# A change to a kernel

A Trainium2 kernel in raw Bass. Each change is traced through the code before it is run; then its result is given, and at the end why.

## The inputs

From the reference program:

~~~python
kernel_name = 'mk_sandwich_d2_jaxref_r8_29ce76'
~~~

The reference program's inputs, by name, type and shape:

~~~text
L0_attn_x: float32 [2, 2048, 128]
L0_attn_Wxproj: float32 [96, 128]
L0_attn_Wdt: float32 [1, 64]
L0_attn_bdt: float32 [1]
L0_attn_Wxs: float32 [16, 128]
L0_attn_A_log: float32 [1, 16]
L0_attn_Wout: float32 [128, 16]
L0_attn_Dp: float32 [128]
L0_ffn_Wg: float32 [8, 128]
L0_ffn_W1: float32 [8, 256, 128]
L0_ffn_W2: float32 [8, 128, 256]
L0_ffn_W3: float32 [8, 256, 128]
L1_attn_gamma: float32 [128]
L1_attn_w_q: float32 [128, 128]
L1_attn_w_kv: float32 [128, 256]
L1_attn_w_out: float32 [128, 128]
L1_ffn_Wg: float32 [8, 128, 512]
L1_ffn_Wu: float32 [8, 128, 512]
L1_ffn_Wd: float32 [8, 512, 128]
L1_ffn_Wr: float32 [128, 8]
~~~

## The kernel

This version passes the check below. Parts that the changes do not touch are left out, as marked.

~~~python
from contextlib import ExitStack
import numpy as np
import concourse.bass as bass
from concourse import mybir
from concourse.bass import ds
F32 = mybir.dt.float32
U32 = mybir.dt.uint32
I32 = mybir.dt.int32
BF16 = mybir.dt.bfloat16
ALU = mybir.AluOpType
ACT = mybir.ActivationFunctionType
AX = mybir.AxisListType
P = 128
NB, L, D = 2, 2048, 128
T = NB * L // P
TB = T // NB
CH = 4
J = TB // CH
W = J * P
# ... lines 20 to 25 left out
GR = NB * CH
# ... lines 27 to 35 left out
NT = 2 * NB * L // P + E1 - 1
ROUNDS = 15
LEAD = 1
ROWS = D + E0
XG = 12
class Tally:
    def __init__(self, eng, sem):
        self.eng, self.sem, self.base, self.i, self.per, self.k = eng, sem, 0, 0, 0, 0
    def begin(self, i, per):
        self.i, self.per, self.k = i, per, 0
    def end(self, trips):
        assert self.k == self.per or trips == 1, (self.k, self.per)
        self.base += trips * self.k
        self.i, self.per, self.k = 0, 0, 0
    def mark(self, ins):
        ins.then_inc(self.sem, 1)
        self.k += 1
        return self.k
    def wait(self, k=None):
        self.eng.wait_ge(self.sem, LEAD + self.i * self.per + (self.base + (self.k if k is None else k)))
def program(nc, inp, outs):
    with ExitStack() as ctx:
        def sb(name, shape, dt=F32):
            return ctx.enter_context(nc.sbuf_tensor(name, shape, dt))
        leading = []
        def sem(name):
            leading.append(ctx.enter_context(nc.semaphore(name)))
            return leading[-1]
        def sw_sem(name):
            return ctx.enter_context(nc.semaphore(name))
# ... lines 66 to 73 stand in the diff
        X = sb("X", [P, NB, CH, W])
        ident = sb("ident", [P, P])
        mhalf = sb("mhalf", [P, 16])
        ones = sb("ones", [P, P])
        arena = sb("arena", [P, 14336])
        def part(at, n, dt=F32):
            v = arena[:, at:at + n]
            return v if dt == F32 else v.bitcast(dt)
# ... lines 82 to 84 left out
        az, ez, lz, rz, dz, dtt, abar, bx, hh, hc = (arena[0:32, k * W:(k + 1) * W] for k in range(10))
# ... lines 86 to 94 left out
        mv = sb("mv", [P, NB, J, 2])
        ve = sb("ve", [P, NB, J])
        rstd = sb("rstd", [P, NB, J])
        nmr = sb("nmr", [P, NB, J])
# ... lines 99 to 102 left out
        xnf = sb("xnf", [P, 2, 2 * W])
        xn = xnf[:, 0].rearrange("p (b j d) -> p b j d", b=NB, j=J)
        xnTA = part(10 * W, 2 * NB * W).rearrange("p (u b w) -> p u b w", u=2, b=NB)
        xnT = xnf[:, 1].rearrange("p (b w) -> p b w", b=NB)
# ... lines 107 to 113 stand in the diff
        wg0 = sb("wg0", [P, E0])
        zero = sb("zero", [P, 4, D])
        blk = sb("blk", [P, P])
        tri = sb("tri", [P, P])
# ... lines 118 to 128 left out
        qi = sb("qi", [P, 2, SEG], I32)
# ... lines 130 to 135 left out
        met = sb("met", [P, 4])
# ... lines 137 to 141 left out
        oneA = part(4096, 2 * T * P // 2, BF16).rearrange("p (u t n) -> p u t n", u=2, t=T)
        hotB = part(8192, T * 4).rearrange("p (t n) -> p t n", t=T)
        oneB = part(8192 + T * 4, 2 * T * 8 // 2, BF16).rearrange("p (u t n) -> p u t n", u=2, t=T)
        ex = part(8704, SEG)
        qT = part(0, T * P).rearrange("p (g w) -> p g w", g=GR)
        squares = part(4096, HD * W).rearrange("p (h w) -> p h w", h=HD)
        pairs = part(4096 + HD * W, W)
        outT = part(4096 + HD * W + W, 2 * W).rearrange("p (g w) -> p g w", g=2)
# ... lines 150 to 156 stand in the diff
        one_hi = part(T * P, 3 * T * NT, BF16).rearrange("p (c k t n) -> p c k t n", c=2, k=3, t=T)
        iota_tb = part(T * P + 3 * T * NT, P // 2, BF16)
        slot_b = part(T * P + 3 * T * NT + P // 2, 2 * T, BF16).rearrange("p (k c t) -> p k c t", k=2, c=2)
        choice_b = part(T * P + 3 * T * NT + P // 2 + 2 * T, T, BF16).rearrange("p (c t) -> p c t", c=2)
# ... lines 161 to 164 left out
        wgu = sb("wgu", [P, E1, 2 * H1])
        vx = small(0, J * VW).rearrange("p (k h e) -> p k h e", k=J, h=HD)
        kx = part(4096, J * HD * KF).rearrange("p (k h f) -> p k h f", k=J, h=HD)
        sums = part(9760, NB * 2 * NF).rearrange("p (b g f) -> p b g f", b=NB, g=2)
        sumsT = part(9760 + NB * 2 * NF, NB * 4 * P).rearrange("p (b r n) -> p b r n", b=NB, r=2)
# ... lines 170 to 181 left out
        shift2 = sb("shift2", [P, GR, J])
        rden = small(1024 + NB * 4 * P, 32).rearrange("p (k n) -> p k n", k=2)
        oT = sb("oT", [P, W])
        tri128 = sb("tri128", [P, P])
        iota_t = sb("iota_t", [P, P])
        slot_pad = sb("slot_pad", [P, NT])
        choice128 = sb("choice128", [P, 2, T])
        rev8 = sb("rev8", [P, E1])
        lg = part(13600, 256).rearrange("p (t e) -> p t e", t=T)
        oh = part(11264, 512).rearrange("p (c t e) -> p c t e", c=2, t=T)
        tmp = part(11776, 256).rearrange("p (t e) -> p t e", t=T)
        both = part(12032, 256).rearrange("p (e t) -> p e t", e=E1)
        scan = part(12288, 256).rearrange("p (e t) -> p e t", e=E1)
# ... lines 195 to 201 stand in the diff
        ftf = sb("ftf", [1, NT])
        fti = sb("fti", [1, NT], I32)
        sif = sb("sif", [P, NT])
        sidx1 = sb("sidx1", [P, NT], I32)
        gidx1 = sb("gidx1", [P, NT], I32)
        gcur = sb("gcur", [P, 4], I32)
        scur = sb("scur", [P, 4], I32)
        lstf = sb("lstf", [P, 4])
        idx = sb("idx", [P, E0, 4], I32)
# ... lines 211 to 214 left out
        xg = part(0, XG * ROWS).rearrange("p (k n) -> p k n", k=XG)
# ... lines 216 to 218 left out
        w2 = sb("w2", [P, E0, 2, D])
# ... lines 220 to 225 left out
        d_acc = [sem(f"d_sums_loaded_{u}") for u in range(2)]
# ... lines 227 to 261 left out
        q_rowst = [sem(f"q_rows_stored_{u}") for u in range(2)]
# ... lines 263 to 271 left out
        r_lists = sem("r_lists")
        f_xtps = sem("f_xt_in_psum")
        f_xt = sem("f_xt")
        f_gate = sem("f_gate_product")
        f_silu = sem("f_silu")
        f_gated = sem("f_gated")
        f_w = sem("f_tile_weights")
        f_y = sem("f_y")
# ... lines 280 to 290 stand in the diff
        f_weights = sem("f_weight_exp")
        d_scaled = sem("d_weights_scaled")
        c_zst = sw_sem("c_sums_cleared")
        c_cnt = sem("c_count")
# ... lines 295 to 306 left out
        f_x, F_X = c_xg[0:4], 16 * T // 8
# ... lines 308 to 325 left out
        s_x = [sem(f"x_loaded_{c}") for c in range(CH)]
# ... lines 327 to 356 left out
        a_rowst = sem("a_rows_stored")
        a_scst = sem("a_scores_stored")
        s_out = sem("out_stored")
# ... lines 360 to 362 left out
        def at_least(eng, signal, n):
            if n > 0:
                eng.wait_ge(signal, LEAD + n)
        def early(g, n):
            return isinstance(g.n, int) and g.n < n
# ... lines 368 to 373 left out
        def pipeline(eng, count, step, lead, lag, chain=None, per=0):
            def alone(s):
                if chain:
                    chain.begin(0, 0)
                step(lambda d: Tile(0, s + d) if 0 <= s + d < count else None)
                if chain:
                    chain.end(1)
            for s in range(-lead, 8):
                alone(s)
            trips = (count - 4) // 4 - 2
            with eng.Fori(0, trips) as i:
                if chain:
                    chain.begin(i, 4 * per)
                for k in range(8, 12):
                    step(lambda d: Tile(i, k + d))
                if chain:
                    chain.end(trips)
            for s in range(8 + 4 * trips, count + lag):
                alone(s)
# ... lines 393 to 399 left out
        def groups(eng, step, lead, lag, first, chain=None, per=0):
            def alone(s):
                if chain:
                    chain.begin(0, 0)
                step(lambda d: Group(0, s + d) if 0 <= s + d < GR else None)
                if chain:
                    chain.end(1)
            last = first + (GR - lead - first) // 2 * 2
            for s in range(-lead, first):
                alone(s)
            with eng.Fori(0, (last - first) // 2) as i:
                if chain:
                    chain.begin(i, 2 * per)
                for k in range(first, first + 2):
                    step(lambda d: Group(i, k + d))
                if chain:
                    chain.end((last - first) // 2)
            for s in range(last, GR + lag):
                alone(s)
# ... lines 419 to 429 stand in the diff
            tiles = dict(wqkv=wqkv, gamma=gamma, wo=wo, wr=wr, mask_head=mask_head, sums_of=sums_of, pairs_of=pairs_of,
                         one_row=one_row, form_main=form_main, form_rest=form_rest, form_pair=form_pair, form_one=form_one,
                         tri128=tri128, iota_t=iota_t,
                         slot_pad=slot_pad, choice128=choice128, rev8=rev8, blk=blk, tri=tri, bits=bits, low_bit=low_bit,
                         pcol=pcol, tile128=tile128, emask=emask)
            for c in range(CH):
                for b in range(NB):
                    sp.dma_start(Xv[:, c, b], x_d[c, :, b]).then_inc(s_x[c], 16)
            for name in LATER:
                sp.dma_start(tiles[name][:], inp[name]).then_inc(s_later, 16)
            for c in range(CH):
                for b in range(NB):
                    sp.wait_ge(a_x1n, LEAD + c * 2 + b + 1)
                    sp.dma_start(row_d[c, b, :, :, 0:D], row[:, b]).then_inc(a_rowst, 16)
                for b in range(NB):
                    sp.wait_ge(a_st, LEAD + c * 2 + b + 1)
                    for h in range(2):
                        q = 2 * (CH * b + c) + h
                        sp.dma_start(srch[q:P:16, :], sT[:, b, h * SEG:(h + 1) * SEG]).then_inc(a_scst, 16)
            sp.wait_ge(a_rowst, LEAD + 32 * CH)
            sp.wait_ge(a_scst, LEAD + SCORES * CH)
            sp.dma_start(wgu[:], inp["wgu"]).then_inc(s_w1, 16)
            sp.dma_start(w13[:], inp["w13"]).then_inc(s_w0, 16)
            sp.dma_start(w2[:], inp["w2"]).then_inc(s_w0, 16)
            sp.wait_ge(c_wtok, LEAD + 1)
            sp.dma_start(x1row_dram.rearrange("(t p) d -> p t d", p=P)[:, :, D:ROWS], wtok[:]).then_inc(c_wst, 16)
            for k in range(4):
                sp.wait_ge(c_acc[k], 16 * E0)
            sum_l = sum_dram.rearrange("(g j p) d -> g p j d", j=J, p=P)
            def load_sums(at):
                g = at(0)
                if g:
                    if not early(g, 2):
                        sp.wait_ge(d_x2, LEAD + g.n - 1)
                    sp.dma_start(acc[:, g.b], sum_l[ds(g.place, 1)].rearrange("o p j d -> (o p) j d")).then_inc(d_acc[g.b], 16)
# ... lines 465 to 471 stand in the diff
                    sp.wait_ge(q_row, LEAD + g.n + 1)
# ... lines 473 to 496 stand in the diff
            nc.gpsimd.memset(mhalf[:], -0.5)
            nc.gpsimd.memset(ones[:], 1.0)
            nc.gpsimd.memset(carry[:], 0.0).then_inc(s_fill, 1)
            pool.wait_ge(s_fill, LEAD + 1)
# ... lines 501 to 505 left out
            def factors(c):
                for b in range(NB):
                    if c + 2 < CH:
                        pool.wait_ge(a_var, LEAD + (c + 2) * 2 + b + 1)
                        nc.gpsimd.tensor_tensor(rstdx[:, b], vex[:, b], mhalf[:, 0:J], ALU.pow).then_inc(a_rstd, 1)
                for var, done in ((a_yvar, a_yrstd), (a_x1var, a_x1rstd)):
                    for b in range(NB):
                        if c >= 0:
                            pool.wait_ge(var, LEAD + c * 2 + b + 1)
                            nc.gpsimd.tensor_tensor(rstd[:, b], ve[:, b], mhalf[:, 0:J], ALU.pow).then_inc(done, 1)
# ... lines 516 to 519 left out
            pc = Tally(pool, s_pch)
            def pool_gate(n):
                pc.wait()
# ... lines 523 to 533 left out
            def add0(e):
# ... lines 535 to 537 left out
                for k in range(4):
                    n = 4 * e + k
                    pool.wait_ge(c_yw, LEAD + n + 1)
                    nc.gpsimd.indirect_dma_start(sum_dram, bass.IndirectOffsetOnAxis(ap=idx[:, e, k:k + 1].bitcast(U32),
                                                                                     axis=0),
                                                 yw[:, n % 8], None, compute_op=ALU.add).then_inc(c_acc[k], 16)
# ... lines 544 to 549 left out
            def power(u, wait, n, done, count=J):
                pool.wait_ge(wait, LEAD + n)
                nc.gpsimd.tensor_tensor(rstd[:, u], ve[:, u], mhalf[:, 0:J], ALU.pow).then_inc(done, 1)
            def key_pass(at):
                g = at(1)
                if g:
                    if not early(g, 2):
                        pool.wait_ge(d_xn, LEAD + g.n - 1)
                    power(g.b, d_fvar, g.n + 1, d_frstd)
                    power(g.b, d_xvar, g.n + 1, d_xrstd)
            groups(pool, key_pass, 1, 0, 2)
            def query_pass(at):
                k = at(-2)
                if k:
                    if not early(k, 2):
                        pool.wait_ge(q_row, LEAD + k.n - 1)
                    power(k.b, q_yvar, k.n + 1, q_yrstd)
                    power(k.b, q_xvar, k.n + 1, q_xrstd)
            each_group(query_pass, 2)
# ... lines 569 to 596 stand in the diff
            tiles = dict(wa=wa, wxp=wxp, wdt=wdt, bdt=bdt, alog=negA, wout=wout, dp=dp, ident=ident, wg0=wg0)
            for name in CON:
                act.dma_start(tiles[name][:], inp[name]).then_inc(s_const, 16)
            for each in leading[2 * opening // 3:opening]:
# ... lines 601 to 604 left out
            ch.begin(0, 0)
            def map_a(c):
                if 0 <= c + 1 < CH:
                    act.wait_ge(a_dt, LEAD + c + 2)
                    at_least(act, a_hc, c + 1)
                    nc.scalar.activation(abar[:], dz[:], ACT.Exp).then_inc(a_bar, 1)
                for b in range(NB):
                    if c >= 0:
                        act.wait_ge(a_ynmr, LEAD + c * 2 + b + 1)
                        for j in range(J):
                            last = nc.scalar.activation(yn[:, b, j], bank[3 + b][:, j * P:(j + 1) * P], ACT.Identity,
                                                        bias=nmr[:, b, j:j + 1], scale=rstd[:, b, j:j + 1])
                        last.then_inc(a_yn, 1)
                for b in range(NB):
                    if c + 2 < CH:
                        act.wait_ge(a_xnmr, LEAD + (c + 2) * 2 + b + 1)
                        at_least(act, a_xt_ps, (c + 1) * 2 + b + 1)
                        for j in range(J):
                            last = nc.scalar.activation(xn[:, b, j], Xv[:, c + 2, b, j], ACT.Identity,
                                                        bias=nmrx[:, b, j:j + 1], scale=rstdx[:, b, j:j + 1])
                        last.then_inc(a_xn, 1)
                for b in range(NB):
                    if c + 2 < CH:
                        act.wait_ge(a_xt_ps, LEAD + (c + 2) * 2 + b + 1)
                        at_least(act, a_y, (c + 1) * 2)
                        nc.scalar.activation(xnTA[:, c % 2, b], bank[b][:], ACT.Copy).then_inc(a_xt, 1)
                if c + 2 < CH:
# ... lines 632 to 639 left out
                    nc.scalar.activation(lz[:], ez[:], ACT.Ln, bias=ones[0:32, 0:1]).then_inc(a_lz, 1)
                for b in range(NB):
                    if c >= 0:
                        act.wait_ge(a_x1t_ps, LEAD + c * 2 + b + 1)
                        at_least(act, a_st_ps, c * 2)
                        nc.scalar.activation(x1T[:, b], bank[5 + b][:], ACT.Copy).then_inc(a_x1t, 1)
                for b in range(NB):
                    if c >= 0:
                        act.wait_ge(a_st_ps, LEAD + c * 2 + b + 1)
                        at_least(act, a_scst, SCORES * c)
                        nc.scalar.activation(sT[:, b], bank[b][0:E0, :], ACT.Copy).then_inc(a_st, 1)
# ... lines 651 to 653 left out
            nc.scalar.activation(base[:, 2:3], bank[4][:, 0:1], ACT.Copy, scale=-1.0).then_inc(c_ex, 1)
            act.wait_ge(c_ex, LEAD + 1)
            nc.scalar.activation(ex[:], srch[:], ACT.Exp, bias=base[:, 2:3]).then_inc(c_ex, 1)
            def move0(at):
                n, m, o = at(1), at(0), at(-1)
                if n:
# ... lines 660 to 662 left out
                    nc.scalar.activation(xgT[:, n.pair], bank[0][:, 0:P], ACT.Copy).then_inc(c_xt, 1)
                if m:
                    act.wait_ge(c_h, LEAD + m.n + 1)
                    nc.scalar.activation(sg[:, m.pair], bank[2 + m.pair][:, 0:H0], ACT.Silu).then_inc(c_sg, 1)
                if o:
# ... lines 668 to 670 left out
                    nc.scalar.activation(gT[:, o.pair], bank[4 + o.pair][:, 0:H0], ACT.Copy).then_inc(c_gt, 1)
            straight(T, move0, 1, 1)
            def normalise(out, src, b):
                for j in range(J):
                    last = nc.scalar.activation(out(j), src(j), ACT.Identity, bias=nmr[:, b, j:j + 1], scale=rstd[:, b, j:j + 1])
                return last
# ... lines 677 to 679 left out
            def key_pass(at):
                g, m = at(1), at(0)
                def evict(j):
                    if m:
# ... lines 684 to 687 left out
                        nc.scalar.activation(kx[:, j, :, P + 1 + HALF:], qkv[:, P:NKV].rearrange("p (h n) -> p h n", h=HD),
                                             ACT.Copy).then_inc(d_kv, 1)
                        nc.scalar.activation(vx[:, j, :, 1:], qkv[:, 0:P].rearrange("p (h e) -> p h e", h=HD),
                                             ACT.Copy).then_inc(d_kv, 1)
# ... lines 692 to 694 left out
                if m:
                    act.wait_ge(d_qt, LEAD + m.n + 1)
                    nc.scalar.activation(qT[:, ds(m.place, 1)].rearrange("p o w -> p (o w)"), bank[7][:],
                                         ACT.Copy).then_inc(q_t, 1)
                evict(3)
                if g:
# ... lines 701 to 703 left out
                    normalise(lambda j: xn[:, g.b, j], tokens(g), g.b).then_inc(d_xn, 1)
# ... lines 705 to 707 left out
                    nc.scalar.activation(xnT[:, g.b], bank[0][:], ACT.Copy).then_inc(d_xt, 1)
            groups(act, key_pass, 1, 0, 2)
            def query_pass(at):
# ... lines 711 to 714 left out
                if m:
                    act.wait_ge(q_otps, LEAD + m.n + 1)
                    nc.scalar.activation(oT[:], bank[6][:], ACT.Copy).then_inc(q_ot, 1)
# ... lines 718 to 720 left out
                if l:
                    act.wait_ge(q_out, LEAD + 2 * l.n + 1)
                    nc.scalar.activation(outT[:, 0], bank[3][:], ACT.Copy).then_inc(q_num, 1)
                if k:
                    act.wait_ge(q_rtps, LEAD + k.n + 1)
                    nc.scalar.activation(x1T[:, 0], bank[6][:], ACT.Copy).then_inc(q_rt, 1)
                if n:
# ... lines 728 to 730 left out
                    nc.scalar.activation(pairs[:], bank[RISE[0]][:], ACT.Square, bias=one_row[:, 0:1]).then_inc(q_sq, 1)
            each_group(query_pass, 3)
            act.wait_ge(r_choices, LEAD + 2)
            nc.scalar.activation(top[:, 1], top[:, 1], ACT.Exp).then_inc(f_weights, 1)
            for q, (c, t) in enumerate(QUARTERS):
                act.wait_ge(r_one_hots, LEAD + 2 * q + 1)
                nc.scalar.activation(one_hi[:, c, 1, t].rearrange("p t n -> p (t n)"),
                                     one_hi[:, c, 0, t].rearrange("p t n -> p (t n)"), ACT.Copy,
                                     scale=pcol[:, 0:1]).then_inc(r_places, 1)
            act.wait_ge(s_w1, LEAD + 32)
            act.wait_ge(r_lists, LEAD + 1)
            def move(at):
                k, m = at(2), at(0)
                if k:
                    act.wait_ge(f_xtps, LEAD + k.n + 1)
                    if not early(k, 4):
                        act.wait_ge(f_up, LEAD + k.n - 3)
                    nc.scalar.activation(xrT[:, k.ring], bank[(0, 7)[k.pair]][:, 0:D], ACT.Copy).then_inc(f_xt, 1)
                if m:
                    act.wait_ge(f_gate, LEAD + m.n + 1)
                    nc.scalar.activation(sgl[:, m.pair], bank[1 + m.pair][:], ACT.Silu).then_inc(f_silu, 1)
                if k:
                    e = act.value_load(fti[0:1, ds(k.n, 1)], min_val=0, max_val=E1 - 1)
                    if not early(k, 2):
                        act.wait_ge(f_up, LEAD + k.n - 1)
# ... lines 756 to 773 stand in the diff
            def stats(src, b, mean_var, out, ready):
                nc.vector.memset(gate[:], 0.0)
                for j in range(J):
                    last = nc.vector.bn_stats(st[:, b, j], src(j))
# ... lines 778 to 784 left out
                nc.vector.tensor_scalar(out[:, b], mean_var[:, b, :, 1], EPS, None, ALU.add).then_inc(ready, 1)
            ch.begin(0, 0)
            def first_stats(c):
                for b in range(NB):
                    dve.wait_ge(s_x[c], LEAD + 32)
                    at_least(dve, a_xn, (c - 1) * 2 + b + 1)
                    stats(lambda j: Xv[:, c, b, j], b, mvx, vex, a_var)
            dve.wait_ge(s_out, LEAD + 0)
# ... lines 793 to 802 left out
            def vector_a(c):
# ... lines 804 to 841 left out
                if c >= 0:
                    for b in range(NB):
                        dve.wait_ge(a_yn, LEAD + c * 2 + b + 1)
                        xc = Xv[:, c, b]
# ... lines 846 to 867 left out
            dve.wait_ge(a_scst, LEAD + SCORES * CH)
            count(step[:], cntb[:, 0:1], hit).then_inc(c_cnt, 1)
            nc.vector.tensor_reduce(cg[:, 3:4], srch[:], AX.X, ALU.max).then_inc(c_mx, 1)
# ... lines 871 to 918 left out
            nc.vector.tensor_tensor_scan(rank[:], onesW[:], sel[:], 0.0, ALU.mult, ALU.add).then_inc(c_post, 1)
# ... lines 920 to 924 left out
            nc.vector.scalar_tensor_tensor(slots[:], rank[:], base[:, 3:4], sel[:], ALU.add, ALU.mult).then_inc(c_q, 1)
# ... lines 926 to 969 left out
            def gated0(at):
                m, o = at(0), at(-2)
                if m:
# ... lines 973 to 975 left out
                    nc.vector.tensor_tensor(gg[:, m.pair], sg[:, m.pair], bank[2 + m.pair][:, H0:], ALU.mult).then_inc(c_gg, 1)
                if o:
                    dve.wait_ge(c_y, LEAD + o.n + 1)
                    dve.wait_ge(c_xg[o.n % 8], 16 * (o.n // 8) + 16)
                    if not early(o, 8):
                        dve.wait_ge(c_acc[o.ring], 16 * (o.lap - 1))
                    nc.vector.tensor_scalar(yw[:, o.n % 8], bank[6 + o.pair][:, 0:D],
                                            xg[:, o.n % XG, D + o.lap:D + o.lap + 1], None, ALU.mult).then_inc(c_yw, 1)
# ... lines 984 to 990 left out
            def stats1(src, u, ready):
                nc.vector.memset(gate[:], 0.0)
                for j in range(J):
                    last = nc.vector.bn_stats(st[:, u, j], src(j))
                ch.mark(last)
                ch.wait()
                nc.vector.memset(gate[:], 0.0)
                for j in range(J):
                    last = nc.vector.bn_aggr(mv[:, u, j], st[:, u, j])
                ch.mark(last)
                ch.wait()
                last = nc.vector.tensor_scalar(ve[:, u], mv[:, u, :, 1], EPS, None, ALU.add)
                if ready is not None:
                    last.then_inc(ready, 1)
                else:
                    ch.mark(last)
                    ch.wait()
# ... lines 1008 to 1011 left out
            xl = X[:].rearrange("p b c (j d) -> p (b c) j d", j=J)
# ... lines 1013 to 1018 left out
            def key_pass(at):
# ... lines 1020 to 1033 left out
                if g:
                    dve.wait_ge(d_acc[g.b], LEAD + 16 * g.trip + 16)
                    stats1(lambda j: acc[:, g.b, j], g.b, d_fvar)
                key_products(l, 3)
                if g:
# ... lines 1039 to 1041 left out
                    for j in range(J):
                        xc = xl[:, ds(g.place, 1), j].rearrange("p o d -> p (o d)")
# ... lines 1044 to 1070 left out
            def query_pass(at):
# ... lines 1072 to 1088 left out
                if m:
                    dve.wait_ge(q_yrstd, LEAD + m.n + 1)
                    for j in range(J):
                        xc = xl[:, m.place, j]
# ... lines 1093 to 1108 left out
                if m:
                    dve.wait_ge(q_xrstd, LEAD + m.n + 1)
                    if not early(m, 2):
                        dve.wait_ge(q_rtps, LEAD + m.n - 1)
                        dve.wait_ge(q_rowst[m.b], LEAD + 16 * m.trip)
                    for j in range(J):
                        last = nc.vector.tensor_scalar(row[:, m.b, j], xl[:, m.place, j], mv[:, m.b, j, 0:1],
                                                       rstd[:, m.b, j:j + 1], ALU.subtract, ALU.mult)
                    last.then_inc(q_row, 1)
            each_group(query_pass, 3)
            ch.end(1)
            dve.wait_ge(q_lgc, LEAD + NB * CH)
            ch.begin(0, 0)
            def do(ins):
                ch.mark(ins)
                ch.wait()
            rv = rev8[:].unsqueeze(1).to_broadcast([P, T, E1])
            for c in range(2):
                do(nc.vector.tensor_reduce(top[:, c], lg[:], AX.X, ALU.max))
                do(nc.vector.tensor_tensor(tmp[:], lg[:], top[:, c].unsqueeze(2).to_broadcast([P, T, E1]), ALU.is_equal))
                do(nc.vector.tensor_tensor(tmp[:], tmp[:], rv, ALU.mult))
                do(nc.vector.tensor_reduce(slot[:, 0], tmp[:], AX.X, ALU.max))
                do(nc.vector.tensor_tensor(oh[:, c], rv, slot[:, 0].unsqueeze(2).to_broadcast([P, T, E1]), ALU.is_equal))
                if c == 0:
                    do(nc.vector.scalar_tensor_tensor(lg[:], oh[:, 0], -3e38, lg[:], ALU.mult, ALU.add))
            nc.vector.tensor_tensor(both[:].rearrange("p e t -> p t e"), oh[:, 0], oh[:, 1], ALU.add).then_inc(r_choices, 1)
# ... lines 1135 to 1140 stand in the diff
            ends = scan[:, :, T - 1]
            nc.vector.memset(off[:, 0, 0:1], 0.0)
            do(nc.vector.tensor_copy(off[:, 0, 1:E1], ends[:, 0:E1 - 1]))
            do(nc.vector.tensor_tensor(off[:, 1], ends, off[:, 0], ALU.subtract))
            do(nc.vector.tensor_scalar(offi[:], off[:, 1], float(P - 1), None, ALU.add))
            do(nc.vector.tensor_scalar(offi[:], offi[:], 7, None, ALU.arith_shift_right))
            do(nc.vector.tensor_copy(off[:, 1], offi[:]))
            do(nc.vector.tensor_tensor_scan(off[:, 2], onesW[:, 0:E1], off[:, 1], 0.0, ALU.mult, ALU.add))
            do(nc.vector.tensor_tensor(off[:, 3], off[:, 2], off[:, 1], ALU.subtract))
            do(nc.vector.scalar_tensor_tensor(off[:, 3], off[:, 3], float(P), off[:, 0], ALU.mult, ALU.subtract))
            do(nc.vector.tensor_tensor(scan[:].rearrange(f2), scan[:].rearrange(f2), bank[2][:, 0:256], ALU.subtract))
            do(nc.vector.tensor_tensor(scan[:].rearrange(f2), scan[:].rearrange(f2), bank[1][:, 0:256], ALU.add))
            do(nc.vector.tensor_tensor(scan[:], scan[:], off[:, 3].unsqueeze(2).to_broadcast([P, E1, T]), ALU.add))
            for c in range(2):
                do(nc.vector.tensor_tensor(tmp[:], oh[:, c], scan[:].rearrange("p e t -> p t e"), ALU.mult))
                do(nc.vector.tensor_reduce(slot[:, c], tmp[:], AX.X, ALU.add))
            do(nc.vector.tensor_copy(sloti[:, 0], slot[:]))
            do(nc.vector.tensor_scalar(sloti[:, 1], sloti[:, 0], P - 1, None, ALU.bitwise_and))
            do(nc.vector.tensor_scalar(sloti[:, 0], sloti[:, 0], 7, None, ALU.arith_shift_right))
            do(nc.vector.tensor_copy(slot_b[:], sloti[:]))
            do(nc.vector.tensor_tensor(ftile[:], iota_t[0:1, 0:NT].unsqueeze(2).to_broadcast([1, NT, E1]),
                                       off[0:1, 2].unsqueeze(1).to_broadcast([1, NT, E1]), ALU.is_ge))
            do(nc.vector.tensor_reduce(ftf[:], ftile[:], AX.X, ALU.add))
            nc.vector.tensor_scalar(fti[:], ftf[:], float(E1 - 1), None, ALU.min).then_inc(r_lists, 1)
            ch.end(1)
# ... lines 1166 to 1169 left out
            for q, (c, t) in enumerate(QUARTERS):
                nc.vector.tensor_tensor(one_hi[:, c, 0, t], across(slot_b[:, 0, c, t], NT), along(iota_tb[:, 0:NT]),
# ... lines 1172 to 1174 left out
                nc.vector.tensor_tensor(one_hi[:, c, 2, t], one_hi[:, c, 0, t], across(choice_b[:, c, t], NT),
                                        ALU.mult).then_inc(r_one_hots, 1)
            dve.wait_ge(r_added, LEAD + 1)
            ch.begin(0, 0)
            do(nc.vector.tensor_tensor(sif[:], bank[3][:, 0:NT], slot_pad[:], ALU.mult))
# ... lines 1180 to 1194 stand in the diff
                    if not early(m, 2):
                        dve.wait_ge(f_y, LEAD + m.n - 1)
                    nc.vector.tensor_tensor(gl[:, m.pair], sgl[:, m.pair], bank[3 + m.pair][:], ALU.mult).then_inc(f_gated, 1)
                if o:
# ... lines 1199 to 1232 stand in the diff
                pe.sem_inc(each, LEAD)
            pe.wait_ge(s_const, LEAD + 16 * len(CON))
            nc.tensor.matmul(bank[7][:, 0:NS], wxp[:], wdt[:], start=True, stop=True).then_inc(s_wdt, 1)
            pe.wait_ge(s_wa, LEAD + 1)
            def products_a(c):
                def outputs(b):
                    if 0 <= c + 1 < CH:
                        pe.wait_ge(a_hc, LEAD + c + 2)
                        at_least(pe, a_yn, (c + 1) * 2)
# ... lines 1242 to 1246 left out
                for b in range(NB):
                    if c + 2 < CH:
                        pe.wait_ge(a_xn, LEAD + (c + 2) * 2 + b + 1)
                        at_least(pe, a_st, c * 2)
# ... lines 1251 to 1283 left out
            nc.tensor.transpose(bank[3][0:1, 0:P], cg[:, 3:4], ident[:]).then_inc(c_mxps, 1)
# ... lines 1285 to 1314 left out
            def experts0(at):
                n, m, o, l = at(1), at(0), at(-1), at(-2)
                if n:
# ... lines 1318 to 1320 left out
                    nc.tensor.transpose(bank[0][:, 0:P], xg[:, n.n % XG, 0:D], ident[:]).then_inc(c_xtps, 1)
# ... lines 1322 to 1414 left out
            def query_pass(at):
# ... lines 1416 to 1490 left out
                if n:
                    pe.wait_ge(q_sq, LEAD + 9 * n.n + 5)
                    nc.tensor.matmul(bank[RISE[0]][:], pairs_of[:], qT[:, n.place], start=True, stop=True).then_inc(q_z, 1)
            each_group(query_pass, 3)
# ... lines 1495 to 1498 left out
            for q, (c, t) in enumerate(QUARTERS):
                pe.wait_ge(r_places, LEAD + q + 1)
                pe.wait_ge(r_one_hots, LEAD + 2 * q + 2)
                for n in range(t.start, t.stop):
                    last = nc.tensor.matmul(bank[3][:, 0:3 * NT].rearrange("p (k n) -> p k n", k=3), one_lo[:, c, n],
# ... lines 1504 to 1507 left out
            pe.wait_ge(r_lists, LEAD + 2)
            def experts(at):
                n, m, o = at(2), at(0), at(-1)
                if n:
# ... lines 1512 to 1518 stand in the diff
                    if not early(m, 2):
                        pe.wait_ge(f_gated, LEAD + m.n - 1)
                    for first, done in ((1, f_gate), (3, f_up)):
                        for h in range(4):
                            at_ = (H1 if first == 3 else 0) + h * P
                            last = nc.tensor.matmul(bank[first + m.pair][:, h * P:(h + 1) * P], wnow[:, m.pair, at_:at_ + P],
                                                    xrT[:, m.ring], start=True, stop=True)
                        last.then_inc(done, 1)
                if o:
                    e = pe.value_load(fti[0:1, ds(o.n, 1)], min_val=0, max_val=E1 - 1)
                    pe.wait_ge(f_gated, LEAD + o.n + 1)
                    if not early(o, 2):
                        pe.wait_ge(f_yr, LEAD + o.n - 1)
                    for h in range(4):
                        last = nc.tensor.matmul(bank[5 + o.pair][:, 0:D], gl[:, o.pair, h * P:(h + 1) * P],
# ... lines 1534 to 1539 stand in the diff
    g = {k: np.asarray(v) for k, v in inputs.items()}
    wxp = g["L0_attn_Wxproj"]
    wa = np.zeros((D, NB, P), np.float32)
    for b in range(NB):
        for q, w in ((1, wxp[64:64 + NS]), (2, wxp[64 + NS:]), (3, g["L0_attn_Wxs"])):
            wa[:, b, 32 * q + NS * b:32 * q + NS * (b + 1)] = w.T
    wout = np.zeros((32, NB, D), np.float32)
# ... lines 1547 to 1549 left out
    wk = wkv[:, :D].reshape(D, HD, DH)
    wqkv = np.concatenate([wkv[:, D:], np.concatenate([wk, wk[:, :, :HALF]], axis=2).reshape(D, HD * KW),
# ... lines 1552 to 1637 left out
~~~

## The check

Each version is built for the chip and then run in the instruction-level simulator with its race detector on. The run must end, and the outputs must be finite and agree with the reference within bounds. A version can fail by a data race, a semaphore race, a deadlock, NaN or inf, wrong values, a read of memory that it has not written, or a refusal by the build. The simulator fills memory that was never written with NaN and refuses most reads of bytes that still belong to an earlier tile.

## Change 1, to the kernel above

~~~diff
--- before.py
+++ after.py
@@ -66,8 +66,8 @@
         bank = [ctx.enter_context(nc.psum_tensor(f"bank{i}", [P, 512], F32)) for i in range(8)]
         x1row_dram = nc.dram_tensor("x1row_dram", [T * P, ROWS], F32, kind="Internal").ap()
         sum_dram = nc.dram_tensor("sum_dram", [T * P, D], F32, kind="Internal").ap()
-        x3row_dram = nc.dram_tensor("x3row_dram", [T * P, D], F32, kind="Internal").ap()
-        y_dram = nc.dram_tensor("y_dram", [2 * T * P + NT * P, D], F32, kind="Internal").ap()
+        x3row_dram = nc.dram_tensor("x3row_dram", [T * P, D + 2], F32, kind="Internal").ap()
+        y_dram = nc.dram_tensor("y_dram", [2 * T * P + NT * P + W, D], F32, kind="Internal").ap()
         CON = ("wa", "wxp", "wdt", "bdt", "alog", "wout", "dp", "ident", "wg0")
         LATER = ("blk", "tri", "bits", "low_bit", "pcol", "tile128", "emask", "wqkv", "gamma", "wo", "wr",
                  "sums_of", "pairs_of", "one_row", "form_main", "form_rest", "form_pair", "form_one", "mask_head", "tri128", "iota_t", "slot_pad", "choice128", "rev8")
@@ -107,7 +107,6 @@
         carry = sb("carry", [32, 1])
         gate = sb("gate", [P, 1])
         yn = sb("yn", [P, NB, J, P])
-        fin = xnf[:].rearrange("p u (c j d) -> p u c j d", c=2, j=J)
         row = sb("row", [P, NB, J, D])
         x1T = sb("x1T", [P, NB, W])
         sT = sb("sT", [E0, NB, W])
@@ -150,7 +149,7 @@
         sgl = part(0, 2 * H1).rearrange("p (u n) -> p u n", u=2)
         gl = part(1024, 2 * H1).rearrange("p (u n) -> p u n", u=2)
         wnow = small(0, 4 * H1).rearrange("p (u n) -> p u n", u=2)
-        xr = part(3072, 4 * D).rearrange("p (u n) -> p u n", u=4)
+        xr = part(3072, 4 * (D + 2)).rearrange("p (u n) -> p u n", u=4)
         xrT = part(2048, 4 * D).rearrange("p (u n) -> p u n", u=4)
         yr = part(3840, 4 * D).rearrange("p (u n) -> p u n", u=4)
         one_lo = part(0, T * P, BF16).rearrange("p (c t n) -> p c t n", c=2, t=T)
@@ -195,7 +194,12 @@
         off = sb("off", [P, 4, E1])
         offi = sb("offi", [P, E1], I32)
         top = sb("top", [P, 2, T])
-        wts = sb("wts", [P, 2, T])
+        wts = sb("wts", [P, T, 2])
+        wrow = sb("wrow", [P, 4])
+        is_of = sb("is_of", [P, 2, NT])
+        sidx0 = sb("sidx0", [P, NT], I32)
+        place_bits = sb("place_bits", [P, 2, NT], I32)
+        ysum = wgu[:].rearrange("p n (c w) -> p n c w", c=2)
         slot = sb("slot", [P, 2, T])
         sloti = sb("sloti", [P, 2, 2, T], I32)
         ftile = sb("ftile", [1, NT, E1])
@@ -280,11 +284,12 @@
         f_yr = sem("f_y_copied")
         f_st = [sw_sem(f"f_rows_stored_{q}") for q in range(4)]
         f_up = sem("f_up_product")
-        g_y = [sem(f"g_results_loaded_{u}") for u in range(2)]
-        g_first = sem("g_first_weighted")
-        g_sum = sem("g_sum")
+        f_wa = sem("f_slot_weights_of_first_choices")
+        f_wt = sem("f_slot_weights")
+        f_wst = sem("f_weights_stored")
+        g_sum = sem("g_sum_in_psum")
+        g_x = sem("g_x_added")
         g_nmr = sem("g_shift")
-        g_yn = sem("g_normalised")
         g_var = sem("g_var")
         g_rstd = sem("g_rstd")
         g_out = sem("g_out")
@@ -419,11 +424,13 @@
         def each_group(step, lag):
             for s in range(GR + lag):
                 step(lambda d: Group(0, s + d) if 0 <= s + d < GR else None)
+        SCORES = 16 * 2 * NB
+        g_y = [(s_x[c], 16 * NB) for c in range(CH)] + [(a_rowst, 16 * NB * CH), (a_scst, SCORES * CH),
+                                                        (d_acc[0], 16 * CH), (d_acc[1], 16 * CH)]
         block = ctx.enter_context(nc.Block())
         x_d = inp["x"].rearrange("(b c j p) d -> c p b j d", b=NB, c=CH, j=J, p=P)
         row_d = x1row_dram.rearrange("(b c j p) d -> c b p j d", b=NB, c=CH, j=J, p=P)
         sum_d = sum_dram.rearrange("(b c j p) d -> c p b j d", b=NB, c=CH, j=J, p=P)
-        SCORES = 16 * 2 * NB
         Xv = X[:, :, :, :].rearrange("p b c (j d) -> p c b j d", j=J)
         @block.sync
         def _(sp):
@@ -465,7 +472,7 @@
                     if early(g, 2) and g.b:
                         sp.dma_start(wd, inp["wd"]).then_inc(s_w1, 16)
             groups(sp, load_sums, 0, 0, 2)
-            row3_d = x3row_dram.rearrange("(g j p) d -> g p j d", j=J, p=P)
+            row3_d = x3row_dram.rearrange("(g j p) d -> g p j d", j=J, p=P)[:, :, :, 0:D]
             def store_rows(at):
                 g = at(0)
                 if g:
@@ -473,24 +480,24 @@
                     sp.dma_start(row3_d[ds(g.place, 1)].rearrange("o p j d -> (o p) j d"),
                                  row[:, g.b]).then_inc(q_rowst[g.b], 16)
             groups(sp, store_rows, 0, 0, 0)
+            sp.wait_ge(f_weights, LEAD + 2)
+            for u in range(2):
+                sp.wait_ge(q_rowst[u], LEAD + 16 * CH)
+            sp.dma_start(x3row_dram.rearrange("(t p) d -> p t d", p=P)[:, :, D:], wts[:]).then_inc(f_wst, 16)
             for q in range(4):
                 sp.wait_ge(f_st[q], 16 * ((NT - q + 3) // 4))
-            y_l = y_dram[0:2 * T * P, :].rearrange("(c g j p) d -> g p c j d", c=2, j=J, p=P)
+            y_l = y_dram[0:2 * T * P, :].rearrange("(c g p j) d -> g p c (j d)", c=2, j=J, p=P)
             out_l = outs[0].rearrange("(g j p) d -> g p j d", j=J, p=P)
             x_l = X[:].rearrange("p b c (j d) -> p (b c) j d", j=J)
-            def results(at):
-                g, l = at(2), at(-1)
-                if g:
-                    if not early(g, 2):
-                        sp.wait_ge(g_sum, LEAD + g.n - 1)
-                    for c in range(2):
-                        sp.dma_start(fin[:, g.b, c], y_l[ds(g.place, 1), :, c].rearrange("o p j d -> (o p) j d")).then_inc(
-                            g_y[g.b], 16)
-                if l:
-                    sp.wait_ge(g_out, LEAD + l.n + 1)
-                    sp.dma_start(out_l[ds(l.place, 1)].rearrange("o p j d -> (o p) j d"),
-                                 x_l[:, ds(l.place, 1)].rearrange("p o j d -> p (o j) d")).then_inc(s_out, 16)
-            groups(sp, results, 2, 1, 2)
+            def load_results(at):
+                g = at(0)
+                sp.dma_start(ysum[:, g.n], y_l[g.place]).then_inc(g_y[g.n][0], 16)
+            each_group(load_results, 0)
+            def store_results(at):
+                g = at(0)
+                sp.wait_ge(g_out, LEAD + g.n + 1)
+                sp.dma_start(out_l[g.place], x_l[:, g.place]).then_inc(s_out, 16)
+            each_group(store_results, 0)
             sp.wait_ge(s_out, LEAD + 16 * NB * CH)
         @block.gpsimd
         def _(pool):
@@ -569,28 +576,35 @@
             pool.wait_ge(r_lists, LEAD + 2)
             for u in range(2):
                 pool.wait_ge(q_rowst[u], LEAD + 16 * CH)
+            pool.wait_ge(f_wst, LEAD + 16)
             def route(at):
                 n = at(3)
                 if n:
                     if not early(n, 4):
                         pool.wait_ge(f_xtps, LEAD + n.n - 3)
+                        pool.wait_ge(f_wt, LEAD + n.n - 3)
                     nc.gpsimd.indirect_dma_start(xr[:, n.ring], None, x3row_dram,
                                                  bass.IndirectOffsetOnAxis(ap=gidx1[:, n.n:n.n + 1].bitcast(U32), axis=0)
                                                  ).then_inc(f_x[n.ring], 16)
                 o = at(-3)
                 if o:
                     pool.wait_ge(f_yr, LEAD + o.n + 1)
+                    if early(o, 1):
+                        pool.wait_ge(r_lists, LEAD + 3)
                     nc.gpsimd.indirect_dma_start(y_dram, bass.IndirectOffsetOnAxis(ap=sidx1[:, o.n:o.n + 1].bitcast(U32),
                                                                                    axis=0),
                                                  yr[:, o.ring], None).then_inc(f_st[o.ring], 16)
             straight(NT, route, 3, 3)
             def last_factor(at):
                 g = at(0)
-                if g:
-                    if not early(g, 2):
-                        pool.wait_ge(g_yn, LEAD + g.n - 1)
-                    power(g.b, g_var, g.n + 1, g_rstd)
-            groups(pool, last_factor, 0, 0, 2)
+                at_least(pool, g_x, g.n - 1)
+                power(g.b, g_var, g.n + 1, g_rstd)
+                pool.wait_ge(g_rstd, LEAD + g.n + 1)
+                at_least(pool, g_out, g.n - 1)
+                pc.mark(nc.gpsimd.tensor_tensor(nmr[:, g.b], mv[:, g.b, :, 0], rstd[:, g.b], ALU.mult))
+                pc.wait()
+                nc.gpsimd.tensor_tensor(nmr[:, g.b], shift2[:, g.place], nmr[:, g.b], ALU.subtract).then_inc(g_nmr, 1)
+            each_group(last_factor, 0)
         @block.scalar
         def _(act):
             ch = Tally(act, s_actch)
@@ -756,18 +770,16 @@
                     nc.scalar.activation(wnow[:, k.pair], wgu[:, ds(e, 1)].rearrange("p o n -> p (o n)"),
                                          ACT.Copy).then_inc(f_w, 1)
             pipeline(act, NT, move, 2, 0)
+            x_l = X[:].rearrange("p b c (j d) -> p (b c) j d", j=J)
             def finish(at):
-                n, m = at(1), at(0)
-                if n:
-                    act.wait_ge(g_y[n.b], LEAD + 32 * n.trip + 32)
-                    for j in range(J):
-                        last = nc.scalar.activation(fin[:, n.b, 0, j], fin[:, n.b, 0, j], ACT.Copy,
-                                                    scale=wts[:, 0, ds(J * n.place + j, 1)])
-                    last.then_inc(g_first, 1)
-                if m:
-                    act.wait_ge(g_nmr, LEAD + m.n + 1)
-                    normalise(lambda j: yn[:, m.b, j], lambda j: yn[:, m.b, j], m.b).then_inc(g_yn, 1)
-            groups(act, finish, 1, 0, 2)
+                g = at(0)
+                act.wait_ge(g_x, LEAD + g.n + 1)
+                act.wait_ge(g_nmr, LEAD + g.n + 1)
+                for j in range(J):
+                    last = nc.scalar.activation(x_l[:, g.place, j], x_l[:, g.place, j], ACT.Identity,
+                                                bias=nmr[:, g.b, j:j + 1])
+                last.then_inc(g_out, 1)
+            each_group(finish, 0)
         @block.vector
         def _(dve):
             ch = Tally(dve, s_dvech)
@@ -1135,6 +1147,11 @@
             nc.vector.tensor_tensor(top[:, 1], top[:, 1], top[:, 0], ALU.subtract).then_inc(r_choices, 1)
             nc.vector.tensor_copy(iota_tb[:], iota_t[:])
             nc.vector.tensor_copy(choice_b[:], choice128[:])
+            dve.wait_ge(f_weights, LEAD + 1)
+            w_of = wts[:].rearrange("p t c -> p c t")
+            do(nc.vector.tensor_scalar(w_of[:, 0], top[:, 1], 1.0, None, ALU.add))
+            do(nc.vector.reciprocal(w_of[:, 0], w_of[:, 0]))
+            nc.vector.tensor_tensor(w_of[:, 1], w_of[:, 0], top[:, 1], ALU.mult).then_inc(f_weights, 1)
             dve.wait_ge(r_counts, LEAD + 2)
             f2 = "p e t -> p (e t)"
             do(nc.vector.tensor_tensor_scan(scan[:].rearrange(f2), onesW[:], bank[2][:, 0:256], 0.0, ALU.mult, ALU.add))
@@ -1180,15 +1197,18 @@
             do(nc.vector.tensor_tensor(sif[:], slot_pad[:], sif[:], ALU.subtract))
             do(nc.vector.tensor_tensor(sif[:], sif[:], bank[3][:, NT:2 * NT], ALU.add))
             do(nc.vector.tensor_tensor(sif[:], sif[:], bank[3][:, 2 * NT:3 * NT], ALU.add))
-            do(nc.vector.tensor_copy(sidx1[:], sif[:]))
-            nc.vector.tensor_scalar(gidx1[:], sidx1[:], T * P - 1, None, ALU.bitwise_and).then_inc(r_lists, 1)
-            dve.wait_ge(f_weights, LEAD + 1)
-            do(nc.vector.tensor_scalar(wts[:, 0], top[:, 1], 1.0, None, ALU.add))
-            do(nc.vector.reciprocal(wts[:, 0], wts[:, 0]))
-            do(nc.vector.tensor_tensor(wts[:, 1], wts[:, 0], top[:, 1], ALU.mult))
+            do(nc.vector.tensor_copy(sidx0[:], sif[:]))
+            nc.vector.tensor_scalar(gidx1[:], sidx0[:], T * P - 1, None, ALU.bitwise_and).then_inc(r_lists, 1)
+            do(nc.vector.tensor_scalar(is_of[:, 1], sif[:], float(T * P), None, ALU.is_ge))
+            do(nc.vector.tensor_scalar(is_of[:, 0], is_of[:, 1], -1.0, 1.0, ALU.mult, ALU.add))
+            do(nc.vector.tensor_scalar(place_bits[:, 0], sidx0[:], P - 1, 2, ALU.bitwise_and, ALU.logical_shift_left))
+            do(nc.vector.tensor_scalar(place_bits[:, 1], sidx0[:], 7, J - 1, ALU.logical_shift_right, ALU.bitwise_and))
+            do(nc.vector.tensor_tensor(place_bits[:, 0], place_bits[:, 0], place_bits[:, 1], ALU.bitwise_or))
+            do(nc.vector.tensor_scalar(sidx1[:], sidx0[:], 9, 9, ALU.logical_shift_right, ALU.logical_shift_left))
+            nc.vector.tensor_tensor(sidx1[:], sidx1[:], place_bits[:, 0], ALU.bitwise_or).then_inc(r_lists, 1)
             ch.end(1)
             def gated(at):
-                m, o = at(0), at(-1)
+                k, m, o = at(2), at(0), at(-1)
                 if m:
                     dve.wait_ge(f_silu, LEAD + m.n + 1)
                     dve.wait_ge(f_up, LEAD + m.n + 1)
@@ -1199,34 +1219,34 @@
                     dve.wait_ge(f_y, LEAD + o.n + 1)
                     if not early(o, 4):
                         dve.wait_ge(f_st[o.ring], 16 * o.lap)
-                    nc.vector.tensor_copy(yr[:, o.ring], bank[5 + o.pair][:, 0:D]).then_inc(f_yr, 1)
-            pipeline(dve, NT, gated, 0, 1)
+                    nc.vector.tensor_scalar(yr[:, o.ring], bank[5 + o.pair][:, 0:D], wrow[:, o.ring:o.ring + 1], None,
+                                            ALU.mult).then_inc(f_yr, 1)
+                if k:
+                    dve.wait_ge(f_x[k.ring], F_X + 16 * k.lap + 16)
+                    if not early(k, 4):
+                        dve.wait_ge(f_yr, LEAD + k.n - 3)
+                    nc.vector.tensor_scalar(wrow[:, k.ring:k.ring + 1], xr[:, k.ring, D:D + 1], is_of[:, 0, ds(k.n, 1)], None,
+                                            ALU.mult).then_inc(f_wa, 1)
+                    dve.wait_ge(f_wa, LEAD + k.n + 1)
+                    nc.vector.scalar_tensor_tensor(wrow[:, k.ring:k.ring + 1], xr[:, k.ring, D + 1:D + 2],
+                                                   is_of[:, 1, ds(k.n, 1)], wrow[:, k.ring:k.ring + 1], ALU.mult,
+                                                   ALU.add).then_inc(f_wt, 1)
+            pipeline(dve, NT, gated, 2, 1)
             def finish(at):
                 m, l = at(0), at(-1)
                 if m:
-                    dve.wait_ge(g_first, LEAD + m.n + 1)
-                    dve.wait_ge(g_y[m.b], LEAD + 32 * m.trip + 32)
-                    if not early(m, 2):
-                        dve.wait_ge(g_out, LEAD + m.n - 1)
+                    dve.wait_ge(g_sum, LEAD + m.n + 1)
+                    at_least(dve, g_nmr, m.n - 1)
+                    ch.begin(0, 0)
+                    stats1(lambda j: bank[m.b][:, j * P:(j + 1) * P], m.b, g_var)
+                    ch.end(1)
+                if l:
+                    dve.wait_ge(g_rstd, LEAD + l.n + 1)
                     for j in range(J):
-                        last = nc.vector.scalar_tensor_tensor(yn[:, m.b, j], fin[:, m.b, 1, j],
-                                                              wts[:, 1, ds(J * m.place + j, 1)], fin[:, m.b, 0, j], ALU.mult,
-                                                              ALU.add)
-                    last.then_inc(g_sum, 1)
-                    dve.wait_ge(g_sum, LEAD + m.n + 1)
-                    stats1(lambda j: yn[:, m.b, j], m.b, g_var)
-                if l:
-                    dve.wait_ge(g_yn, LEAD + l.n + 1)
-                    xc = xl[:, ds(l.place, 1)].rearrange("p o j d -> p (o j) d")
-                    nc.vector.tensor_tensor(xc, xc, yn[:, l.b], ALU.add).then_inc(g_out, 1)
-                if m:
-                    dve.wait_ge(g_rstd, LEAD + m.n + 1)
-                    ch.mark(nc.vector.scalar_tensor_tensor(nmr[:, m.b], mv[:, m.b, :, 0], -1.0, rstd[:, m.b], ALU.mult,
-                                                           ALU.mult))
-                    ch.wait()
-                    nc.vector.tensor_tensor(nmr[:, m.b], nmr[:, m.b], shift2[:, ds(m.place, 1)].rearrange("p o j -> p (o j)"),
-                                            ALU.add).then_inc(g_nmr, 1)
-            groups(dve, finish, 0, 1, 2, ch, 3)
+                        last = nc.vector.scalar_tensor_tensor(xl[:, l.place, j], bank[l.b][:, j * P:(j + 1) * P],
+                                                              rstd[:, l.b, j:j + 1], xl[:, l.place, j], ALU.mult, ALU.add)
+                    last.then_inc(g_x, 1)
+            each_group(finish, 1)
         @block.tensor
         def _(pe):
             for each in leading[opening:] + leading[0:opening // 3]:
@@ -1512,7 +1532,7 @@
                     pe.wait_ge(f_x[n.ring], F_X + 16 * n.lap + 16)
                     if not early(n, 2):
                         pe.wait_ge(f_xt, LEAD + n.n - 1)
-                    nc.tensor.transpose(bank[(0, 7)[n.pair]][:, 0:D], xr[:, n.ring], ident[:]).then_inc(f_xtps, 1)
+                    nc.tensor.transpose(bank[(0, 7)[n.pair]][:, 0:D], xr[:, n.ring, 0:D], ident[:]).then_inc(f_xtps, 1)
                 if m:
                     pe.wait_ge(f_xt, LEAD + m.n + 1)
                     pe.wait_ge(f_w, LEAD + m.n + 1)
@@ -1534,6 +1554,14 @@
                                                 wd[:, ds(e, 1), h].rearrange("p o n -> p (o n)"), start=(h == 0), stop=(h == 3))
                     last.then_inc(f_y, 1)
             pipeline(pe, NT, experts, 2, 1)
+            def add_choices(at):
+                g = at(0)
+                pe.wait_ge(g_y[g.n][0], LEAD + g_y[g.n][1] + 16)
+                at_least(pe, g_x, g.n - 1)
+                for c in range(2):
+                    last = nc.tensor.matmul(bank[g.b][:], ident[:], ysum[:, g.n, c], start=(c == 0), stop=(c == 1))
+                last.then_inc(g_sum, 1)
+            each_group(add_choices, 0)
 def kernel(**inputs):
     import concourse.bacc as _bacc
     from concourse.bass_utils import run_bass_kernel_spmd as _run
~~~

### Trace

1. Hunks in order.
 - `x3row_dram` rows grow to D+2 = 130; `y_dram` gains W = 512 rows.
 - View `fin` goes.
 - `xr` becomes 4×130 words at arena 3072.
 - `wts` becomes [P,T,2]; new `wrow`, `is_of`, `sidx0`, `place_bits`; `ysum` views `wgu`.
 - Old `g_y`, `g_first`, `g_yn` go; `f_wa`, `f_wt`, `f_wst`, `g_x` come. The new `g_y` reuses `s_x`, `a_rowst`, `a_scst`, `d_acc`.
 - SP: a weights store, loads into `ysum`, stores of the output.
 - Pool: waits on `f_wst`, `f_wt`, `r_lists`; it computes `nmr`.
 - ACT: a bias add on X.
 - DVE: earlier weights, index bits, `wrow`, and a new finish.
 - PE: `add_choices` on banks 0 and 1.

2. Space and semaphores. `xr` ends at 3072+520 = 3592, below `yr` at 3840. Four semaphores leave (two `g_y`, `g_first`, `g_yn`) and four enter, so the count is level. The SBUF growth is 16+568+284+568 bytes per partition; the total cannot be formed because declarations are left out.

3. Are the reused counts right? `s_x[c]` gets NB×16 = 32 at the start, and `(s_x[c], 16 * NB)` gives a PE wait of 1+32+16 = 49. `a_rowst` gets 2×4×16 = 128, matching `sp.wait_ge(a_rowst, LEAD + 32 * CH)`. `a_scst` gets 64×4 = 256, matching `SCORES * CH`. `d_acc[u]` gets four loads, 64. Each PE wait needs every increment, so no partial mixture meets it; the older waits were passed before SP reached the loads. That makes 4+2+2 = 8 entries for GR = 8.

4. Weights, now early. ACT does Exp after `r_choices` 2 and raises `f_weights` to LEAD+1; it waits only afterwards on `r_one_hots`. DVE's new wait at LEAD+1 follows its own second `r_choices` increment, so there is no cycle. `do` separates the add and the reciprocal, and the multiply makes LEAD+2. SP waits for that and for both `q_rowst` before `[:, :, D:], wts[:]`; both sides are [128,32,2]. Token t·128+p gets `wts[p,t]`, the order that the old `J * n.place + j` used. Pool's `pool.wait_ge(f_wst, LEAD + 16)` puts all 130 columns in DRAM before the first gather.

5. Index arithmetic. A token is g·512 + j·128 + p, and `y_l` now reads rows as (c g p j). `place_bits[:,0]` = (v&127)<<2, `place_bits[:,1]` = (v>>7)&3, and `sidx1` keeps v>>9<<9. For v = 4096+3·512+2·128+5 = 5893 the result is 5632+20+2 = 5654, which is c=1, g=3, p=5, j=2. Could pads hit result rows? 8192 is a multiple of 512, so values at or above it stay there, and the map is one-to-one within a block. If pads fall within the old table of 8192+71·128 = 17280 rows, the largest image is below 17408, and the table has 17792. The initial values of `slot_pad` are left out. Both ops of each two-op instruction are bitwise on int32; the Trainium skill says raw-bit shifts and logic are exact.

6. `r_lists`: `fti` makes 1, `gidx1` makes 2, `sidx1` makes 3. Pool gathers after 2, and its first scatter waits for LEAD+3. The `bank[3]` reads finish, through `do`, before 2, so PE's later products there are safe. `is_of` depends on `sif`, also through `do`.

7. The `gated` pipeline, lead 2, lag 1, NT = 71: plain steps −2..7, 14 trips covering 8..63, then 64..71. k runs 0..70. At step 0, k=2 needs gather 2, which pool issues at its step −1 with no old wait. At step 20, k=22: gather 22 is issued at pool step 19 after `f_xtps` and `f_wt` through tile 18 (DVE step 16); pool step 18's scatter waited on `f_yr` of tile 15 (DVE step 16). Everything lies earlier, so no cycle. At step 68, k=70 is the last.

8. Overwrite of `xr`: gather n waits for `f_wt` LEAD+n−3, covering tile n−4, the former user of the ring slot, and `f_xtps` covers PE. Overwrite of `wrow`: `dve.wait_ge(f_yr, LEAD + k.n - 3)` covers tile k−4.

9. Is `wrow` visible when `yr` reads it? A DVE read-after-write needs a wait, and none on `f_wt` stands on DVE. The Trainium skill calls the VectorE queue strict FIFO. Tile o's `wrow` is written in step o−2, and `gl(o)` is issued later, in step o. PE's product for o waits for `f_gated`, and DVE waits for `f_y` of o before `yr`. That round trip follows completion of a later DVE instruction; for o=70, `wrow` comes in step 68 and `gl(70)` in step 70. Within a tile, `dve.wait_ge(f_wa, LEAD + k.n + 1)` separates the two writes.

10. Values: for c=0, `is_of` is (1,0) and the result takes w0; for c=1 it takes w1. Pads gather a real row, so all is finite. `yr` takes one PSUM tensor and a pointer scalar, which is legal.

11. `ysum` over `wgu`: does ACT still read `wgu`? SP waits for 18,18,18,17 scatters; each follows `f_yr`, `f_y`, `f_up`, and PE's up products follow `f_w`. All reads are done. The load shape is [128,2,512] on both sides, and every row 0..8191 was scattered.

12. `add_choices`: fp32 identity times 512 columns, start then stop, one full bank. Banks 0 and 1 held transposes and gate products, whose ACT readers finished before `g_y` can rise. Group 2 waits for `g_x` LEAD+1, so group 0's bank reads are over; group 7 waits for LEAD+6. DVE can read bank 0 for group 0 while PE writes bank 1 for group 1.

13. The finish loop. DVE step 0: stats(0). Step 1: stats(1), then X += bank·rstd for group 0 after `g_rstd`. Step 2: `g_sum` of 2 needs `g_x` of 0, from step 1; `g_nmr` of 0 needs only pool's group 0. Step 8: l=7 only. Pool group 2 overwrites `rstd[:,0]` after `g_x` of 0 and `nmr[:,0]` after `g_out` of 0. `mv` is guarded by `at_least(dve, g_nmr, m.n - 1)`. Pool waits for `g_rstd` and then for `pc` between dependent operations, and has no PSUM operand. `stats1` makes two marks in `ch.begin(0, 0)`/`ch.end(1)`, a static count. Whether `pc` was ended before is not printed, but its base and k add up either way.

14. The result is x + y·rstd + (shift2 − mean·rstd), the old formula. ACT waits for `g_x` and `g_nmr`; SP stores after `g_out`, eight stores, 128 in `s_out`, as awaited.

15. Weighing: no fault has been found. The riskiest access is the `yr` read of `wrow`, closed by `dve.wait_ge(f_y, LEAD + o.n + 1)` through `f_gated`. What remains are the SBUF total and the unseen `slot_pad`. The forecast is a pass.

Verdict before the run: it passes the check (chance of passing: 84 in 100).

### Result

The version passed the check. It also gave the right result on a Trainium2 chip.

## Why change 1 passed

A near version failed with a semaphore race:

~~~text
SemaphoreRace: PE (I-8851) waits for semaphore $162 g_results_loaded_0 >= 17, which can be met by SP (I-202) (incremented it to 17) and also by SP (I-208) (incremented it to 65): on hardware the wait may pass after either.
~~~

From that version to this one:

~~~diff
--- before.py
+++ after.py
@@ -285,5 +285,4 @@
         f_st = [sw_sem(f"f_rows_stored_{q}") for q in range(4)]
         f_up = sem("f_up_product")
-        g_y = [sem(f"g_results_loaded_{u}") for u in range(2)]
         f_wa = sem("f_slot_weights_of_first_choices")
         f_wt = sem("f_slot_weights")
@@ -426,9 +425,11 @@
             for s in range(GR + lag):
                 step(lambda d: Group(0, s + d) if 0 <= s + d < GR else None)
+        SCORES = 16 * 2 * NB
+        g_y = [(s_x[c], 16 * NB) for c in range(CH)] + [(a_rowst, 16 * NB * CH), (a_scst, SCORES * CH),
+                                                        (d_acc[0], 16 * CH), (d_acc[1], 16 * CH)]
         block = ctx.enter_context(nc.Block())
         x_d = inp["x"].rearrange("(b c j p) d -> c p b j d", b=NB, c=CH, j=J, p=P)
         row_d = x1row_dram.rearrange("(b c j p) d -> c b p j d", b=NB, c=CH, j=J, p=P)
         sum_d = sum_dram.rearrange("(b c j p) d -> c p b j d", b=NB, c=CH, j=J, p=P)
-        SCORES = 16 * 2 * NB
         Xv = X[:, :, :, :].rearrange("p b c (j d) -> p c b j d", j=J)
         @block.sync
@@ -491,5 +492,5 @@
             def load_results(at):
                 g = at(0)
-                sp.dma_start(ysum[:, g.n], y_l[g.place]).then_inc(g_y[g.b], 16)
+                sp.dma_start(ysum[:, g.n], y_l[g.place]).then_inc(g_y[g.n][0], 16)
             each_group(load_results, 0)
             def store_results(at):
@@ -1556,5 +1557,5 @@
             def add_choices(at):
                 g = at(0)
-                pe.wait_ge(g_y[g.b], LEAD + 16 * g.trip + 16)
+                pe.wait_ge(g_y[g.n][0], LEAD + g_y[g.n][1] + 16)
                 at_least(pe, g_x, g.n - 1)
                 for c in range(2):
~~~

The easiest place to break was the wait of PE for the loads into `ysum`. `each_group(load_results, 0)` sends eight loads from SP with no wait between them, so all can be in flight together.

In the near version the four loads of one parity shared `g_y[g.b]`. They raise it by 16 each, from 1 to 65. PE waited for `LEAD + 16 * g.trip + 16`, which is 17 for the first even group. The message says that this wait can be met by I-202, which brought it to 17, and also by I-208, which brought it to 65; I-208 is likely the fourth even load. The DMA page of the Trainium skill gives the reason: completions of two DMAs in flight on one semaphore mix, so 16 increments need not come from the first load, and each in-flight slot needs its own semaphore.

This version gives each of the eight groups its own semaphore, `g_y[g.n][0]`, left over from earlier finished loads or stores. PE waits for `LEAD + g_y[g.n][1] + 16`. For `s_x[c]` that is 1+32+16 = 49: its earlier 32 are complete, since DVE waited for `LEAD + 32`, and only one load is left to supply the last 16. The other four end at 145, 273, 81 and 81 in the same way.

The trace in hindsight. Step 3 decided it: it counted the earlier increments of each reused semaphore and found that every PE wait needs all of them, so one load alone can meet it. Step 15 ranked the `wrow` read as the riskiest access, while the near run shows the load semaphores to be the place that broke. Steps 2 and 5 left open the SBUF total and the starting values of `slot_pad`, both on left-out lines; the build and the right result settle them for this version. Step 13 left open whether `pc` was ended; the result shows no fault there. The near version on a chip: not run.

To carry over. When several DMA loads are issued without waits between them and a consumer waits for each in turn, check that each load in flight has its own semaphore; where an old semaphore is reused, check that the wait counts all its earlier increments and that the new increment is ordered after each earlier wait on it, or after the increments which that wait counted.
